# Layer-1 attention reciprocals: the path from the SBUF columns to the DRAM scratch, with its buffers and semaphores

A Trainium2 kernel in raw Bass, reviewed for correctness before it was run.

## The reference

~~~python
import numpy as np
import jax
import jax.numpy as jnp
def _softmax(x, axis=-1):
    return jax.nn.softmax(x, axis=axis)
def _gelu(x):
    return jax.nn.gelu(x, approximate=True)
def _silu(x):
    return jax.nn.silu(x)
def _sigmoid(x):
    return jax.nn.sigmoid(x)
def _layernorm(x, axis=-1, eps=1e-05):
    m = jnp.mean(x, axis=axis, keepdims=True)
    v = jnp.var(x, axis=axis, keepdims=True)
    return (x - m) / jnp.sqrt(v + eps)
def _scatter_add(tgt, idx, src, axis=0):
    return tgt.at[idx].add(src)
def _segment_sum(src, seg, n):
    return jax.ops.segment_sum(src, seg, n)
kernel_name = 'mk_gnn_ffn_d1_gnn_r8_9b7e7c'
def setup_inputs(seed: int=0):
    np.random.seed(seed)
    _w = jnp.asarray
    def _rec_inputs():
        import jax
        import jax.numpy as jnp
        _gk = jax.random.key(seed)
        x = -0.0001126 + 1 * jax.random.normal(jax.random.fold_in(_gk, 1), (1250, 768), jnp.float32)
        _s = jax.random.randint(jax.random.fold_in(_gk, 2), (10000,), 0, 1250, jnp.int32)
        _d = jax.random.randint(jax.random.fold_in(_gk, 3), (10000,), 0, 1250, jnp.int32)
        _loop = jnp.arange(1250, dtype=jnp.int32)
        src = jnp.concatenate([_s, _d, _loop])
        dst = jnp.concatenate([_d, _s, _loop])
        _o = jnp.argsort(dst, stable=True)
        src = src[_o]
        dst = dst[_o]
        return (x, src, dst)
    x, src, dst = _rec_inputs()
    def _L0_gnn_setup():
        import jax, jax.numpy as jnp
        import numpy as np
        N_NODES = 1250
        NEG_SLOPE = 0.2
        EPS = 1e-16
        def gat_layer(x, W, att_src, att_dst, bias, src, dst, heads, out_ch, concat):
            n = x.shape[0]
            h = (x @ W.T).reshape(n, heads, out_ch)
            a_src = jnp.einsum('nhc,hc->nh', h, att_src)
            a_dst = jnp.einsum('nhc,hc->nh', h, att_dst)
            e = a_src[src] + a_dst[dst]
            e = jax.nn.leaky_relu(e, NEG_SLOPE)
            m = jax.ops.segment_max(e, dst, num_segments=n)
            ex = jnp.exp(e - m[dst])
            denom = jax.ops.segment_sum(ex, dst, num_segments=n)
            alpha = ex / (denom[dst] + EPS)
            msg = alpha[:, :, None] * h[src]
            out = jax.ops.segment_sum(msg, dst, num_segments=n)
            if concat:
                out = out.reshape(n, heads * out_ch)
            else:
                out = out.mean(axis=1)
            return out + bias
        key = jax.random.key(seed)
        ks = jax.random.split(key, 12)
        x = jax.random.normal(ks[0], (N_NODES, 768), dtype=jnp.float32)
        edge_index = jax.random.randint(ks[1], (2, 20000), 0, N_NODES, dtype=jnp.int64)
        s1 = 1.0 / np.sqrt(768.0)
        W1 = jax.random.normal(ks[2], (8 * 128, 768), dtype=jnp.float32) * s1
        att_src1 = jax.random.normal(ks[3], (8, 128), dtype=jnp.float32) * (1.0 / np.sqrt(128.0))
        att_dst1 = jax.random.normal(ks[4], (8, 128), dtype=jnp.float32) * (1.0 / np.sqrt(128.0))
        b1 = jnp.zeros((8 * 128,), dtype=jnp.float32)
        s2 = 1.0 / np.sqrt(1024.0)
        W2 = jax.random.normal(ks[5], (1 * 768, 1024), dtype=jnp.float32) * s2
        att_src2 = jax.random.normal(ks[6], (1, 768), dtype=jnp.float32) * (1.0 / np.sqrt(768.0))
        att_dst2 = jax.random.normal(ks[7], (1, 768), dtype=jnp.float32) * (1.0 / np.sqrt(768.0))
        b2 = jnp.zeros((768,), dtype=jnp.float32)
        return {'x': x, 'edge_index': edge_index, 'W1': W1, 'att_src1': att_src1, 'att_dst1': att_dst1, 'b1': b1, 'W2': W2, 'att_src2': att_src2, 'att_dst2': att_dst2, 'b2': b2}
    _L0_gnn_all = _L0_gnn_setup()
    _L0_gnn_in = {k: v for k, v in _L0_gnn_all.items() if k in ('W1', 'att_src1', 'att_dst1', 'b1', 'W2', 'att_src2', 'att_dst2', 'b2')}
    del _L0_gnn_all
    def _L0_ffn_setup():
        import jax, jax.numpy as jnp
        import numpy as np
        ATOM = {'vm': 0, 'im': 1, 'cm': 2, 'sc': 3, 'cc': 4}
        TASK_PAIRS = [('vm', 'sc'), ('vm', 'cc'), ('im', 'sc'), ('im', 'cc'), ('cm', 'sc'), ('cm', 'cc')]
        SRC_IDX = np.array([[ATOM[l], ATOM[r]] for l, r in TASK_PAIRS], dtype=np.int32)
        DST_IDX = np.array([[ATOM[r], ATOM[l]] for l, r in TASK_PAIRS], dtype=np.int32)
        NCLS = 6
        NATOMS = 5
        def _l2norm(x, eps=1e-12):
            return x / jnp.clip(jnp.linalg.norm(x, axis=-1, keepdims=True), eps)
        key = jax.random.key(seed)
        ks = jax.random.split(key, 12)
        B, NPATCH, D, H = (64, 197, 768, 384)
        std = 0.02
        x = jax.random.normal(ks[0], (B, NCLS + NPATCH, D), dtype=jnp.float32)
        fc1_w = jax.random.normal(ks[1], (H, D), dtype=jnp.float32) * std
        fc1_b = jnp.zeros((H,), jnp.float32)
        fc2_w = jax.random.normal(ks[2], (D, H), dtype=jnp.float32) * std
        fc2_b = jnp.zeros((D,), jnp.float32)
        gate_pair = jax.random.normal(ks[3], (NCLS, 2, D), dtype=jnp.float32) * std
        atom_in_w = jax.random.normal(ks[4], (NATOMS, H, D), dtype=jnp.float32) * std
        atom_in_b = jax.random.normal(ks[5], (NATOMS, H), dtype=jnp.float32) * std
        atom_out_w = jax.random.normal(ks[6], (NATOMS, D, H), dtype=jnp.float32) * std
        atom_out_b = jax.random.normal(ks[7], (NATOMS, D), dtype=jnp.float32) * std
        balance_bias = jnp.zeros((NCLS, 2), jnp.float32)
        return {'x': x, 'fc1_w': fc1_w, 'fc1_b': fc1_b, 'fc2_w': fc2_w, 'fc2_b': fc2_b, 'gate_pair': gate_pair, 'atom_in_w': atom_in_w, 'atom_in_b': atom_in_b, 'atom_out_w': atom_out_w, 'atom_out_b': atom_out_b, 'balance_bias': balance_bias}
    _L0_ffn_all = _L0_ffn_setup()
    _L0_ffn_in = {k: v for k, v in _L0_ffn_all.items() if k in ('fc1_w', 'fc1_b', 'fc2_w', 'fc2_b', 'gate_pair', 'atom_in_w', 'atom_in_b', 'atom_out_w', 'atom_out_b', 'balance_bias')}
    del _L0_ffn_all
    return {'x': x, 'src': src, 'dst': dst, 'L0_gnn_W1': _L0_gnn_in['W1'], 'L0_gnn_att_src1': _L0_gnn_in['att_src1'], 'L0_gnn_att_dst1': _L0_gnn_in['att_dst1'], 'L0_gnn_b1': _L0_gnn_in['b1'], 'L0_gnn_W2': _L0_gnn_in['W2'], 'L0_gnn_att_src2': _L0_gnn_in['att_src2'], 'L0_gnn_att_dst2': _L0_gnn_in['att_dst2'], 'L0_gnn_b2': _L0_gnn_in['b2'], 'L0_ffn_fc1_w': _L0_ffn_in['fc1_w'], 'L0_ffn_fc1_b': _L0_ffn_in['fc1_b'], 'L0_ffn_fc2_w': _L0_ffn_in['fc2_w'], 'L0_ffn_fc2_b': _L0_ffn_in['fc2_b'], 'L0_ffn_gate_pair': _L0_ffn_in['gate_pair'], 'L0_ffn_atom_in_w': _L0_ffn_in['atom_in_w'], 'L0_ffn_atom_in_b': _L0_ffn_in['atom_in_b'], 'L0_ffn_atom_out_w': _L0_ffn_in['atom_out_w'], 'L0_ffn_atom_out_b': _L0_ffn_in['atom_out_b'], 'L0_ffn_balance_bias': _L0_ffn_in['balance_bias']}
def reference(x, src, dst, L0_gnn_W1, L0_gnn_att_src1, L0_gnn_att_dst1, L0_gnn_b1, L0_gnn_W2, L0_gnn_att_src2, L0_gnn_att_dst2, L0_gnn_b2, L0_ffn_fc1_w, L0_ffn_fc1_b, L0_ffn_fc2_w, L0_ffn_fc2_b, L0_ffn_gate_pair, L0_ffn_atom_in_w, L0_ffn_atom_in_b, L0_ffn_atom_out_w, L0_ffn_atom_out_b, L0_ffn_balance_bias):
    import jax
    import jax.numpy as jnp
    def _L0_gnn_ref(x, edge_index, W1, att_src1, att_dst1, b1, W2, att_src2, att_dst2, b2):
        import jax, jax.numpy as jnp
        import numpy as np
        N_NODES = 1250
        NEG_SLOPE = 0.2
        EPS = 1e-16
        def gat_layer(x, W, att_src, att_dst, bias, src, dst, heads, out_ch, concat):
            n = x.shape[0]
            h = (x @ W.T).reshape(n, heads, out_ch)
            a_src = jnp.einsum('nhc,hc->nh', h, att_src)
            a_dst = jnp.einsum('nhc,hc->nh', h, att_dst)
            e = a_src[src] + a_dst[dst]
            e = jax.nn.leaky_relu(e, NEG_SLOPE)
            m = jax.ops.segment_max(e, dst, num_segments=n)
            ex = jnp.exp(e - m[dst])
            denom = jax.ops.segment_sum(ex, dst, num_segments=n)
            alpha = ex / (denom[dst] + EPS)
            msg = alpha[:, :, None] * h[src]
            out = jax.ops.segment_sum(msg, dst, num_segments=n)
            if concat:
                out = out.reshape(n, heads * out_ch)
            else:
                out = out.mean(axis=1)
            return out + bias
        src, dst = (edge_index[0], edge_index[1])
        h = gat_layer(x, W1, att_src1, att_dst1, b1, src, dst, heads=8, out_ch=128, concat=True)
        h = jax.nn.relu(h)
        out = gat_layer(h, W2, att_src2, att_dst2, b2, src, dst, heads=1, out_ch=768, concat=True)
        return out
    def _L0_ffn_ref(x, fc1_w, fc1_b, fc2_w, fc2_b, gate_pair, atom_in_w, atom_in_b, atom_out_w, atom_out_b, balance_bias):
        import jax, jax.numpy as jnp
        import numpy as np
        ATOM = {'vm': 0, 'im': 1, 'cm': 2, 'sc': 3, 'cc': 4}
        TASK_PAIRS = [('vm', 'sc'), ('vm', 'cc'), ('im', 'sc'), ('im', 'cc'), ('cm', 'sc'), ('cm', 'cc')]
        SRC_IDX = np.array([[ATOM[l], ATOM[r]] for l, r in TASK_PAIRS], dtype=np.int32)
        DST_IDX = np.array([[ATOM[r], ATOM[l]] for l, r in TASK_PAIRS], dtype=np.int32)
        NCLS = 6
        NATOMS = 5
        def _l2norm(x, eps=1e-12):
            return x / jnp.clip(jnp.linalg.norm(x, axis=-1, keepdims=True), eps)
        src = jnp.asarray(SRC_IDX)
        dst = jnp.asarray(DST_IDX)
        D = x.shape[-1]
        H = atom_in_w.shape[1]
        cls_tokens = x[:, :NCLS]
        patch_tokens = x[:, NCLS:]
        patch_out = jax.nn.gelu(patch_tokens @ fc1_w.T + fc1_b, approximate=False) @ fc2_w.T + fc2_b
        gate_in = _l2norm(cls_tokens.astype(jnp.float32))
        gate_w = _l2norm(gate_pair.astype(jnp.float32))
        gate_logits = jnp.einsum('bnd,nrd->bnr', gate_in, gate_w) + balance_bias[None]
        route_probs = jax.nn.softmax(gate_logits, axis=-1)
        chosen_route = jnp.argmax(route_probs, axis=-1)
        hid_all = jax.nn.gelu(jnp.einsum('bnd,ahd->bnah', cls_tokens, atom_in_w) + atom_in_b[None, None], approximate=False)
        sh_pair = hid_all[:, jnp.arange(NCLS)[:, None], src, :]
        route_out_w = atom_out_w[dst.reshape(-1)].reshape(NCLS, 2, D, H)
        route_candidates = jnp.einsum('bnrh,nrdh->bnrd', sh_pair, route_out_w) + atom_out_b[dst][None]
        chosen_w = jnp.take_along_axis(route_probs, chosen_route[..., None], axis=-1)
        chosen_cand = jnp.take_along_axis(route_candidates, chosen_route[:, :, None, None], axis=2)[:, :, 0]
        cls_out = chosen_cand * chosen_w.astype(chosen_cand.dtype)
        return jnp.concatenate([cls_out, patch_out], axis=1)
    edge_index = jnp.stack([src, dst])
    x = x + _L0_gnn_ref(_layernorm(x, axis=-1), edge_index, L0_gnn_W1, L0_gnn_att_src1, L0_gnn_att_dst1, L0_gnn_b1, L0_gnn_W2, L0_gnn_att_src2, L0_gnn_att_dst2, L0_gnn_b2)
    x = x + _L0_ffn_ref(_layernorm(x, axis=-1)[None], L0_ffn_fc1_w, L0_ffn_fc1_b, L0_ffn_fc2_w, L0_ffn_fc2_b, L0_ffn_gate_pair, L0_ffn_atom_in_w, L0_ffn_atom_in_b, L0_ffn_atom_out_w, L0_ffn_atom_out_b, L0_ffn_balance_bias)[0]
    return x
_drawn_inputs = setup_inputs
def setup_inputs(seed=0):
    import zlib
    import numpy as np
    out = dict(_drawn_inputs(seed))
    spreads = {'L0_gnn_b1': (0.0, 0.1),
     'L0_gnn_b2': (0.0, 0.1),
     'L0_ffn_fc1_b': (0.0, 0.334),
     'L0_ffn_fc2_b': (0.0, 0.1),
     'L0_ffn_balance_bias': (0.0, 0.8)}
    factors = {'L0_gnn_att_dst1': 5.077,
     'L0_gnn_att_src2': 7.814,
     'L0_gnn_att_dst2': 64.0,
     'L0_ffn_gate_pair': 64.0,
     'L0_ffn_atom_in_w': 8.0,
     'L0_ffn_atom_in_b': 30.805,
     'L0_ffn_atom_out_w': 8.0,
     'L0_ffn_atom_out_b': 64.0}
    for name, (base, spread) in spreads.items():
        noise = np.random.default_rng([zlib.crc32(name.encode()), seed]).standard_normal(out[name].shape)
        drawn = base * np.exp(spread * noise) if base else spread * noise
        out[name] = jnp.asarray(drawn.astype(out[name].dtype))
    for name, factor in factors.items():
        out[name] = (out[name] * factor).astype(out[name].dtype)
    return out
~~~

## The kernel before

This version passed the check below.

Parts that the change does not touch are left out, as marked.

~~~python
from contextlib import ExitStack
import concourse.bass as bass
from concourse import mybir
F32 = mybir.dt.float32
F32R = mybir.dt.float32r
F16 = mybir.dt.float16
I32 = mybir.dt.int32
ACT = mybir.ActivationFunctionType
ALU = mybir.AluOpType
RMAX = bass.bass_isa.ReduceOp.max
N, D = 1250, 768
H, C = 8, 128
HC = H * C
FH = 384
NE = 21250
NP = 125
NT = N // NP
NG = NT // 2
GW = 2 * NP
CE = 125
NCH = NE // CE
NS = NCH // 2
SUB = 5
NW = NT * SUB
WD = N // NW
TRIP = 3
VISIT = 2 * TRIP - 1
NTRIP = (NCH + VISIT - 1) // VISIT
COLS = 2 * NCH + 4
CLOSE = 16
KD, KC, KF = D // 128, HC // 128, FH // 128
HALF = D // 2
NCLS, NATOM = 6, 5
TOK = 32
QW = D // 4
UNIT0, PIECE = 256, 128
UNITS = [range(0, 8), range(8, NATOM * KF)]
SLOPE = 0.2
EPS = 1e-16
LN_EPS = 1e-5
NORM_EPS = 1e-12
FLOOR = -1e29
FIRST = 8 * NP
FUSED = NT - 2
CENTRED = range(0, FUSED)
ROWT = FUSED - 1
ROWN = ROWT * NP
WH = HC + 2 * H
THIRDS = ((6, 0, 352), (7, 352, 704), (5, 704, WH))
HALVES = ((6, 0, 512), (7, 512, HC))
LOGIT0 = HC - 704
TURNED = 256
CUT = 112
ROWS = ((0, CUT), (CUT, NP))
TWO = 16 * len(ROWS)
TBANK = [0, 1, 6, 7, 5]
FIRST_TBANK = [0, 1, 2, 3, 5]
T5BANK = [[0, 1, 4, 5, 6]] + [[0, 1, 3, 0, 1]] * (NG - 1)
YBANK = [0, 1, 6]
COLUMN0 = 256
ATOM_SRC = [(0, 3), (0, 4), (1, 3), (1, 4), (2, 3), (2, 4)]
def ds(start, size):
    return bass.ds(start, size)
def alone(engine):
    engine.nop(nofuse=True)
def freed(engine, semaphore, value):
    if not (isinstance(value, int) and value <= 0):
        engine.wait_ge(semaphore, value)
def at(hh, k, lag):
    kk = k - lag
    return (kk // NG) % 2, kk % NG, 2 * NG * hh + kk, 2 * hh + kk // NG
# ... lines 72 to 75 left out
def gnn_ffn_kernel(nc, x, src_cols, dst_cols, dst_rows, W1, W1T, as1T, ad1T, b1c, W2, W2T, as2T, ad2T,
                   b2, fc1T, fc1b, fc2T, fc2b, gate_pair, atom_inT, atom_inb, atom_outT, atom_outb,
                   balance, out):
    h1_d = nc.dram_tensor("h1_scratch", (N, HC), F32).ap()
    row_d = nc.dram_tensor("src_logit_rows", (H, 2, N), F32).ap()
    lc_d = nc.dram_tensor("log_count_scratch", (N, N), F32).ap()
    rden_d = nc.dram_tensor("reciprocal_scratch", (H, N), F32).ap()
    ctx = ExitStack()
    with ctx:
        def sb(name, shape, dt=F32, where=ctx):
            return where.enter_context(nc.sbuf_tensor(name, shape, dt))
        def sem(name):
            return ctx.enter_context(nc.semaphore(name))
# ... lines 89 to 168 left out
        LC = sb("LC", [NP, NT, N])
# ... lines 170 to 197 left out
        rows1 = sb("rows1", [H, 2, N], F32, p1)
        tile_rows = [sb(f"tile_rows{p}", [2 * H, NP], F32, p1) for p in range(2)]
        cols = [sb(f"cols{p}", [NP, 2 * H], F32, p1) for p in range(2)]
        p1.close()
        p3 = ExitStack()
        asb = [sb("asb0", [128, 2, N], F32, p3), None]
        L = [sb(f"L{r}", [NP, N], F32, p3) for r in range(4)]
        asb[1] = sb("asb1", [128, 2, N], F32, p3)
        nadh = [sb(f"nadh{q}", [NP, NT], F32, p3) for q in range(2)]
        mx = [sb(f"mx{q}", [NP, NT], F32, p3) for q in range(2)]
        nm = [sb(f"nm{q}", [NP, NT], F32, p3) for q in range(2)]
        den = [sb(f"den{q}", [NP, NT], F32, p3) for q in range(2)]
        dn = [sb(f"dn{q}", [NP, NT], F32, p3) for q in range(2)]
        rden = [sb(f"rden{q}", [NP, NT], F32, p3) for q in range(2)]
        h1s = [sb(f"h1s{q}", [NP, NT, C], F32, p3) for q in range(2)]
        rrow = sb("rrow", [NT, H, NP + 3], F32, p3)
        wrow2 = sb("wrow2", [2, HC], F32, p3)
        pad3 = sb("pad3", [128, 4064], F32, p3)
        PT = [sb(f"PT{s}", [NP, NT, GW], F32, p3) for s in range(2)]
        hT = sb("hT", [C, H, N], F32, p3)
        p3.close()
        p4 = ExitStack()
        w2_ctx = ExitStack()
        w2_hi = sb("w2_hi", [128, KC, D + 2], F32R, w2_ctx)
        w2_ctx.close()
        x2 = [sb(f"x2_{j}", [NP, D], F32, p4) for j in range(2)]
        fc1_sb = sb("fc1_sb", [128, KD, FH], F32, p4)
        fc2_sb = sb("fc2_sb", [128, KF, D], F32, p4)
        pad5 = sb("pad5", [128, 16], F32, p4)
        hi_ctx = ExitStack()
        h1Tt_hi = [sb(f"h1Tt_hi{p}", [C, H, NP], F32R, hi_ctx) for p in range(2)]
# ... lines 229 to 266 left out
        bank = [ctx.enter_context(nc.psum_tensor(f"bank{b}", [128, 512], F32)) for b in range(8)]
# ... lines 268 to 283 left out
        span_step, span_turned, edge_step, plan_ready = (
            sem(n) for n in ("span_step", "span_turned", "edge_step", "plan_ready"))
        plan_step, g16_set = sem("plan_step"), sem("g16_set")
        hot_ready = [sem(f"hot_ready{w}") for w in range(SUB)]
        hot_used = [sem(f"hot_used{w}") for w in range(SUB)]
        cnt_full, ln_done, lc_done = (sem(n) for n in ("cnt_full", "ln_done", "lc_done"))
        lc_in = [sem(f"lc_in{g}") for g in range(NG)]
        lc_stored = [sem(f"lc_stored{p}") for p in range(2)]
        nmr_ready, asb_first = sem("nmr_ready"), sem("asb_first")
        as1c_out, row1_full, row1_out = sem("as1c_out"), sem("row1_full"), sem("row1_out")
        head_first = sem("head_first")
        head_in = [sem(f"head_in{q}") for q in range(2)]
        asb_in = [sem(f"asb_in{q}") for q in range(2)]
        nadh_done, stt_done, max_done, nm_ready = (sem(n) for n in ("nadh_done", "stt_done", "max_done", "nm_ready"))
        exp_done, tb_full, tb_evac, agg_done = (sem(n) for n in ("exp_done", "tb_full", "tb_evac", "agg_done"))
        dn_done, rden_ready, rden_turned, rden_rows = (
            sem(n) for n in ("dn_done", "rden_ready", "rden_turned", "rden_rows"))
        agg_out, rden_stored, scaled, relu_done = (sem(n) for n in ("agg_out", "rden_stored", "scaled", "relu_done"))
        rd_in = [sem(f"rd_in{p}") for p in range(2)]
        tile_ready, h2_full, h2a_done, h2b_done = (sem(n) for n in ("tile_ready", "h2_full", "h2a_done", "h2b_done"))
        row_full, row_out = sem("row_full"), sem("row_out")
        lct_in, bo_in, t5_high = sem("lct_in"), sem("bo_in"), sem("t5_high")
        stt5, max5, nm5_ready, exp5 = sem("stt5"), sem("max5"), sem("nm5_ready"), sem("exp5")
        t5_full, t5_evac, y_full, y_evac = sem("t5_full"), sem("t5_evac"), sem("y_full"), sem("y_evac")
        dn5_done, rden5_done, agg5 = sem("dn5_done"), sem("rden5_done"), sem("agg5")
        x5_in, xb_done = sem("x5_in"), sem("xb_done")
        x2_done = [sem(f"x2_done{j}") for j in range(2)]
        ln_step, y_ready = sem("ln_step"), sem("y_ready")
        x2f_done = [sem(f"x2f_done{j}") for j in range(2)]
        hid_full, gelu_done, ffn_full = sem("hid_full"), sem("gelu_done"), sem("ffn_full")
        out_done = [sem(f"out_done{j}") for j in range(2)]
        out_stored = [sem(f"out_stored{j}") for j in range(2)]
# ... lines 316 to 327 left out
        def _(sp):
# ... lines 329 to 365 left out
            def load_features(q, h):
                for a, b in ROWS:
                    sp.dma_start(h1s[q][a:b, :, :], h1_d[:, ds(h * C, C)].rearrange("(s p) c -> p s c", p=NP)[a:b, :, :]
                                 ).then_inc(head_in[q], 16)
            def load_logits(q, h):
                row = row_d[ds(h, 1), :, :].rearrange("a b n -> a (b n)")
                sp.dma_start(asb[q][:, :, :].rearrange("p b n -> p (b n)"), row.to_broadcast([128, 2 * N])
                             ).then_inc(asb_in[q], 16)
# ... lines 374 to 385 left out
            sp.wait_ge(h1_stored[0], TWO * NG)
            for a, b in ROWS:
                sp.dma_start(h1s[0][a:b, 8, :], h1_d[FIRST:FIRST + NP, 0:C][a:b, :]).then_inc(head_first, 16)
            store_lc(9)
            load_lc(8)
            for p in range(2):
                sp.wait_ge(h1_stored[p], TWO * NG)
            load_lc(9)
            sp.wait_ge(rows_stored, 32)
            sp.wait_ge(xt_full, NT)
            load_logits(1, 1)
            load_features(1, 1)
            sp.wait_ge(wattp, 1)
            for k in range(KD):
                load_w2n(k)
            def store_reciprocals(h):
                sp.wait_ge(rden_rows, h + 1)
                sp.dma_start(rden_d[ds(h, 1), :].rearrange("a (t n) -> (a t) n", t=NT),
                             rrow[:, ds(h, 1), 0:NP].rearrange("t a n -> t (a n)")).then_inc(rden_stored, 16)
            with sp.Fori(0, H // 2 - 1) as hh:
                for q in range(2):
                    sp.wait_ge(stt_done, NT * (2 * hh + q) + NT)
                    load_logits(q, 2 * hh + q + 2)
                    store_reciprocals(2 * hh + q)
                    sp.wait_ge(agg_done, NG * (2 * hh + q) + NG)
                    load_features(q, 2 * hh + q + 2)
            sp.wait_ge(wattp, 3)
            sp.dma_start(w2_sb[:, :, 0:D], W2T.rearrange("(k p) n -> p k n", p=128)).then_inc(w2_in, 16)
            def load_reciprocals(t):
                if t >= 2:
                    sp.wait_ge(scaled, t - 1)
                sp.dma_start(rdT[t % 2][:, :, :], rden_d.rearrange("(a h) n -> a h n", a=1)[:, :, t * NP:(t + 1) * NP]
                             .to_broadcast([C, H, NP])).then_inc(rd_in[t % 2], 16)
            for h in range(H - 2, H):
                store_reciprocals(h)
            sp.wait_ge(max_done, NT * H)
            sp.wait_ge(rden_stored, 16 * H)
            for t in range(2):
                load_reciprocals(t)
            sp.wait_ge(agg_done, NG * H)
            sp.wait_ge(agg_out, NG * H)
            for p in range(2):
                sp.wait_ge(lc_stored[p], TWO * NG)
            def lc_load(n):
                if n > 0:
                    sp.wait_ge(max5, n)
                for a, b in ROWS:
                    sp.dma_start(LCt[a:b, :], lc_d[n * NP + a:n * NP + b, :]).then_inc(lct_in, 16)
            def out_store(i, j):
                first = NCLS if i == j == 0 else 0
# ... lines 436 to 500 left out
        def _(pool):
            pool.memset(ident[:, :], 0.0).then_inc(consts_made, 1)
            pool.wait_ge(consts_made, 1)
            pool.affine_select(out=ident[:, :], in_=ident[:, :], compare_op=ALU.not_equal, fill=1.0,
                               base=0, pattern=[[-1, 128]], channel_multiplier=1).then_inc(consts_made, 1)
            pool.memset(zeros16[:, :], 0.0).then_inc(consts_made, 1)
            pool.memset(tiny[:, :], 2.0 ** -60).then_inc(consts_made, 1)
            pool.iota(tlo[:, :], pattern=[[WD, NW]], base=0, channel_multiplier=0,
                      allow_small_or_imprecise_dtypes=True).then_inc(consts_made, 1)
            pool.iota(cidx[:, 0, :], pattern=[[-1, 2]], base=NCH, channel_multiplier=-2,
                      allow_small_or_imprecise_dtypes=True).then_inc(consts_made, 1)
            pool.iota(cidx[:, 1, :], pattern=[[1, 2]], base=1, channel_multiplier=2,
                      allow_small_or_imprecise_dtypes=True).then_inc(consts_made, 1)
            for w in range(SUB):
                pool.memset(sixteens[:, w:w + 1], float(16 ** w)).then_inc(consts_made, 1)
            for j in range(2):
                pool.iota(iota2[:, :, j], pattern=[[1, SUB * NP]], base=0, channel_multiplier=0,
                          allow_small_or_imprecise_dtypes=True).then_inc(consts_made, 1)
            pool.memset(powers[:, 0:1], -0.5).then_inc(powers_set, 1)
            pool.memset(powers[:, 1:4], 0.5).then_inc(powers_set, 1)
            def scale_by_sums(t):
# ... lines 522 to 525 left out
                pool.tensor_tensor(rstd[:, t:t + 1], var[p][:, :], powers[:, 0:1], ALU.pow).then_inc(rstd_ready, 1)
                if t not in CENTRED:
                    pool.wait_ge(rstd_ready, 2 * t + 1)
                    pool.wait_ge(xn_ready, 1)
# ... lines 530 to 579 left out
        def _(act):
# ... lines 581 to 674 left out
            for k in range(KD):
                act.wait_ge(w1_in[k // 2], 16)
                act.copy(w1_hi[:, k, 0:HC], w1_sb[:, k, 0:HC]).then_inc(w1_hi_done, 1)
            means(1)
            centre(1)
# ... lines 680 to 690 left out
            for i in range(2, NT):
# ... lines 692 to 709 left out
                if i in (2, 3, 5, 6):
                    log_counts({2: 2, 3: 3, 5: 6, 6: 7}[i])
            def exp(hh, k, first=False, last=False):
                if last:
                    return
                q, g, n, h = at(hh, k, 0)
                act.wait_ge(nm_ready, n + 1)
                for j in range(2):
                    r, t = (2 * k + j) % 4, 2 * g + j
                    e = act.activation(L[r][:, :], L[r][:, :], ACT.Exp, bias=nm[q][:, t:t + 1], scale=1.0,
                                       accum_out=den[q][:, t:t + 1])
                e.then_inc(exp_done, 1)
            def evac(hh, k, first=False, last=False):
                lag = 1
                if (first and k < lag) or (last and k - lag >= 2 * NG):
                    return
                q, g, n, h = at(hh, k, lag)
                for b in range(5):
                    act.wait_ge(tb_full, NG * n + b + 1)
                    if b == 0 and not (first and k - lag < 2):
                        act.wait_ge(agg_done, n + -1)
                    act.copy(PT[(k - lag) % 2][:, 2 * b:2 * b + 2, :],
                             bank[turned_bank(first, k - lag, b)][0:NP, 0:2 * GW].rearrange("p (s n) -> p s n", s=2)
                             ).then_inc(tb_evac, 1)
            def rows_out_of(hh, k, first=False, last=False):
                lag = 1
                if (first and k < lag) or (last and k - lag >= 2 * NG):
                    return
                q, g, n, h = at(hh, k, lag)
                if g < NG - 1:
                    return
                act.wait_ge(rden_turned, h + 1)
                act.copy(rrow[:, ds(h, 1), 0:NP].rearrange("t a n -> t (a n)"), bank[4][0:NT, 0:NP]).then_inc(rden_rows, 1)
            def sums_out(hh, k, first=False, last=False):
                lag = 3
                if (first and k < lag) or (last and k - lag >= 2 * NG):
                    return
                q, g, n, h = at(hh, k, lag)
                if first and k == lag:
                    for p in range(2):
                        act.wait_ge(h1_stored[p], TWO * NG)
                    act.wait_ge(rows_stored, 32)
                act.wait_ge(agg_done, n + 1)
                act.copy(hT[:, ds(h, 1), g * GW:(g + 1) * GW].rearrange("c h n -> c (h n)"),
                         bank[2 + (k - lag) % 2][:, 0:GW]).then_inc(agg_out, 1)
            def step(hh, k, **at_end):
                evac(hh, k, **at_end)
                exp(hh, k, **at_end)
                rows_out_of(hh, k, **at_end)
                sums_out(hh, k, **at_end)
            for k in range(2 * NG):
                step(0, k, first=True)
                if k == 1:
                    features_out(NT - 1)
                    store_h1(NT - 1)
            with act.Fori(1, H // 2) as hh:
                for k in range(2 * NG):
                    step(hh, k)
            step(H // 2 - 1, 2 * NG, last=True)
            act.wait_ge(w2_in, 16)
            act.wait_ge(watt_done, 6)
            act.wait_ge(tb_full, NG * NG * H)
            act.wait_ge(stt_done, NT * H)
            def w2_higher(ks):
                for k in ks:
                    act.copy(w2_hi[:, k, :], w2_sb[:, k, :]).then_inc(w2_hi_done, 1)
            def finish(p, i):
                act.wait_ge(scaled, 2 * i + (p + 1))
                for h in range(H):
                    part = hT[:, h:h + 1, ds((2 * i + p) * NP, NP)].rearrange("c h n -> c (h n)")
                    r = act.activation(part, part, ACT.Relu, bias=b1_sb[:, h:h + 1], scale=1.0)
                r.then_inc(relu_done, 1)
            def tile_of_hT(p, i):
                freed(act, h2_full, 2 * i + (p - 1))
                act.wait_ge(relu_done, 2 * i + (p + 1))
                alone(act)
                act.copy(h1Tt_hi[p][:, :, :], hT[:, :, ds((2 * i + p) * NP, NP)]).then_inc(tile_ready, 1)
            def h2_out(p, i):
                act.wait_ge(h2_full, 2 * i + (p + 1))
                for b in range(2):
                    c = act.copy(h2_hi[:, ds(2 * i + p, 1), b * HALF:(b + 1) * HALF].rearrange("p t n -> p (t n)"),
                                 bank[2 * p + b][0:NP, 0:HALF])
                c.then_inc(h2a_done, 1)
            w2_higher(range(0, KC // 2))
            step(H // 2 - 1, 2 * NG + 1, last=True)
            w2_higher(range(KC // 2, KC))
            act.wait_ge(bias_in, 16 * 2)
            finish(0, 0)
            tile_of_hT(0, 0)
            step(H // 2 - 1, 2 * NG + 2, last=True)
            finish(1, 0)
            tile_of_hT(1, 0)
# ... lines 802 to 811 left out
            def exp_5(n):
                j = n % 2
                act.wait_ge(nm5_ready, n + 1)
                act.activation(L5[j][:, :], L5[j][:, :], ACT.Exp, bias=nm5[:, j:j + 1], scale=1.0,
                               accum_out=den5[:, j:j + 1]).then_inc(exp5, 1)
            def evac_5(i, first=False):
                for b in range(5):
                    act.wait_ge(t5_full, 5 * i + b + 1)
                    if b == 0 and not first:
                        act.wait_ge(agg5, 2 * i)
                    act.copy(PT5_hi[:, 2 * b:2 * b + 2, :],
                             bank[T5BANK[i][b]][0:NP, 0:2 * GW].rearrange("p (s n) -> p s n", s=2)).then_inc(t5_high, 1)
            def ffn_5(i, tokens=False):
                for c in range(3):
                    act.wait_ge(y_full, 3 * i + c + 1)
                    act.copy(yT[:, 2 * c:2 * c + 2, :, :], bank[YBANK[c]][:, 0:2 * GW]
                             .rearrange("p (k j n) -> p k j n", k=2, j=2)).then_inc(y_evac, 1)
                if tokens:
                    act.wait_ge(y_evac, 3)
                    act.copy(tokT[:, :, :], yT[:, :, 0, 0:TOK]).then_inc(tokT_done, 1)
                for m in range(KF):
                    if m != 1:
# ... lines 834 to 838 left out
            def units_out(part):
                for c in range(0, len(UNITS[part]), 4):
                    rows, at0 = TOK * min(4, len(UNITS[part]) - c), c // 4 * PIECE
                    last = act.copy(pre[0:rows, at0:at0 + PIECE], bank[7][0:rows, UNIT0 + at0:UNIT0 + at0 + PIECE])
                last.then_inc(pre_done, 1)
            def hidden_of_atoms(part):
# ... lines 845 to 853 left out
            h2_out(1, NG - 1)
            evac_5(0, first=True)
            exp_5(2)
            exp_5(3)
            evac_5(1)
            ffn_5(0, tokens=True)
            units_out(0)
            act.wait_ge(cls_in, 16 * 3)
# ... lines 862 to 882 left out
        def _(pe):
# ... lines 884 to 886 left out
            def spans_turned():
                pe.wait_ge(consts_made, 2)
                keep_busy(26)
                pe.wait_ge(span_step, 6)
                pe.transpose(bank[2][0:2 * NW, 0:NS], vv[:, :], ident[0:NS, 0:NS]).then_inc(span_turned, 1)
                keep_busy(8)
                pe.wait_ge(span_step, 7)
# ... lines 894 to 904 left out
            def count_edges(t, plan_of_t):
# ... lines 906 to 924 left out
                pe.matmul(bank[0][0:NP, 0:CLOSE], zeros16[:, 0:NP],
                          iota2[:, :, :].rearrange("p r j -> p (r j)")[:, 0:CLOSE],
                          start=False, stop=True, skip_group_check=True).then_inc(cnt_full, 1)
            def turn(t):
                pe.wait_ge(xn_ready, t + 1)
# ... lines 930 to 1041 left out
            for k in range(KD):
                mm = pe.transpose(bank[5][:, 256 + 2 * H * k:256 + 2 * H * (k + 1)], wrow1[:, k * 128:(k + 1) * 128],
                                  ident[0:2 * H, 0:2 * H])
            mm.then_inc(wattp, 1)
            products(1, parts=(1,), pieces=THIRDS[:1])
# ... lines 1047 to 1065 left out
            products(NT - 1, parts=(0, 1))
            def turn_bank(hh, k, b, first=False, last=False):
                lag = 1
                if (first and k < lag) or (last and k - lag >= 2 * NG):
                    return
                q, g, n, h = at(hh, k, lag)
                if b == 0:
                    pe.wait_ge(exp_done, n + 1)
                if first and k == lag and b == 3:
                    pe.wait_ge(row1_out, 1)
                if first and k == lag + 1 and b == 2:
                    pe.wait_ge(h1_out, NT)
                if b == 0 and not (first and k == lag):
                    pe.wait_ge(tb_evac, NG * n)
                if first and b == 4:
# ... lines 1081 to 1084 left out
                for s in range(2):
                    for j in range(2):
                        mm = pe.transpose(bank[turned_bank(first, k - lag, b)][0:NP, (2 * s + j) * NP:(2 * s + j + 1) * NP],
                                          L[(2 * (k - lag) + j) % 4][:, (2 * b + s) * NP:(2 * b + s + 1) * NP],
                                          ident[0:NP, 0:NP])
                mm.then_inc(tb_full, 1)
            def aggregate(hh, k, b, first=False, last=False):
                lag = 2
                if (first and k < lag) or (last and k - lag >= 2 * NG):
                    return
                q, g, n, h = at(hh, k, lag)
                if b == 0:
                    pe.wait_ge(tb_evac, NG * n + NG)
                    if first and k == lag:
                        pe.wait_ge(head_first, 2 * TWO)
                    elif g == 0:
                        pe.wait_ge(head_in[q], TWO * (hh + 1))
                    if not (first and k - lag < 2):
                        pe.wait_ge(agg_out, n + -1)
                if first and k == lag and b == 4:
                    pe.wait_ge(head_in[q], TWO * (hh + 1))
                for s in range(2 * b, 2 * b + 2):
                    mm = pe.matmul(bank[2 + (k - lag) % 2][:, 0:GW], h1s[q][:, s, :], PT[(k - lag) % 2][:, s, :],
                                   start=(s == 0), stop=(s == NT - 1))
                if b == 4:
                    mm.then_inc(agg_done, 1)
            def turn_reciprocals(hh, k, first=False, last=False):
                lag = 1
                if (first and k < lag) or (last and k - lag >= 2 * NG):
                    return
                q, g, n, h = at(hh, k, lag)
                if g < NG - 1:
                    return
                pe.wait_ge(rden_ready, h + 1)
                if not (first and q == 0):
                    pe.wait_ge(rden_rows, h)
                pe.transpose(bank[4][0:NT, 0:NP], rden[q][:, :], ident[0:NP, 0:NP]).then_inc(rden_turned, 1)
            def step(hh, k, **at_end):
                for b in range(5):
                    turn_bank(hh, k, b, **at_end)
                turn_reciprocals(hh, k, **at_end)
                for b in range(5):
                    aggregate(hh, k, b, **at_end)
            pe.wait_ge(ln_done, NT)
            for k in range(2 * NG):
                if k == 6:
                    pe.wait_ge(w2n_in, 16 * KD)
                    pe.wait_ge(att_in, 16 * 2)
                    pe.wait_ge(tb_evac, NG * (k - 1))
                    for m in range(KD):
                        for c in range(4):
                            mm = pe.matmul(bank[5][32 * c:32 * c + 2, 0:256], att2[:, :, m], w2n_sb[:, m, c * 256:(c + 1) * 256],
                                           start=(m == 0), stop=(m == KD - 1))
                    mm.then_inc(wattp, 1)
                if k == 8:
                    pe.wait_ge(tb_evac, NG * (k - 1))
                    for c in range(KC):
                        mm = pe.transpose(bank[5][:, 2 * c:2 * (c + 1)], wrow2[:, c * 128:(c + 1) * 128],
                                          ident[0:2, 0:2])
                    mm.then_inc(wattp, 1)
                step(0, k, first=True)
                if k == 1:
                    products(NT - 1, parts=(2,))
            with pe.Fori(1, H // 2) as hh:
                for k in range(2 * NG):
                    step(hh, k)
            for k in range(2 * NG, 2 * NG + 2):
                step(H // 2 - 1, k, last=True)
            pe.wait_ge(rden_rows, H)
            pe.wait_ge(tb_evac, NG * NG * H)
            def second_features(p, i):
                pe.wait_ge(tile_ready, 2 * i + (p + 1))
                freed(pe, h2a_done, 2 * i + (p - 1))
                freed(pe, h2b_done, 2 * i + (p - 1))
                for part, (rows, weights, split) in enumerate(((h1Tt_hi, w2_hi, w2_hi_done), (h1Tt_hi, w2_lo, w2_lo_done),
                                                               (h1Tt_lo, w2_hi, None))):
                    if part == 2:
                        pe.wait_ge(tile_lo_done, 2 * i + (p + 1))
                    for k in range(KC):
                        if part < 2 and p == 0 and isinstance(i, int) and i == 0:
                            pe.wait_ge(split, k + 1)
                        for b, (c0, w) in enumerate(((0, HALF), (HALF, HALF + 2))):
                            mm = pe.matmul(bank[2 * p + b][0:NP, 0:w], rows[p][:, k, :], weights[:, k, c0:c0 + w],
                                           start=(part == 0 and k == 0), stop=(part == 2 and k == KC - 1))
                mm.then_inc(h2_full, 1)
            def spread_logits(p, i):
                pe.wait_ge(h2b_done, 2 * i + (p + 1))
                freed(pe, row_out, 2 * i + (p - 1))
                pe.transpose(bank[4 + p][0:NP, 0:NP], as2c[p][:, 0:1].to_broadcast([NP, NP]), ident[0:NP, 0:NP]
                             ).then_inc(row_full, 1)
            second_features(0, 0)
# ... lines 1176 to 1195 left out
            def turn_5(i, b):
# ... lines 1197 to 1211 left out
                for s in range(2):
                    for j in range(2):
                        mm = pe.transpose(bank[T5BANK[i][b]][0:NP, (2 * s + j) * NP:(2 * s + j + 1) * NP],
                                          L5[j][:, (2 * b + s) * NP:(2 * b + s + 1) * NP], ident[0:NP, 0:NP])
                mm.then_inc(t5_full, 1)
            def turn_units(part):
                pe.wait_ge(pre_done, part + 1)
                for c in range(0, len(UNITS[part]), 4):
                    rows, at0 = TOK * min(4, len(UNITS[part]) - c), c // 4 * PIECE
                    mm = pe.transpose(bank[c // 4][:, 0:rows], pre[0:rows, at0:at0 + PIECE],
                                      ident[0:rows, 0:rows])
                mm.then_inc(units_turned, 1)
            TERMS = {"hh": (PT5_hi, h2_hi), "hl": (PT5_hi, h2_lo), "lh": (PT5_lo, h2_hi)}
            def add_5(i, j, b, term, sources):
                rows, features = TERMS[term]
                for s in sources:
                    if j == 0 and b == 0 and s % 2 == 0 and term != "hl":
                        pe.wait_ge(t5_high if term == "hh" else t5_evac, 5 * i + s // 2 + 1)
                    mm = pe.matmul(bank[2 + 2 * j + b][0:NP, 0:HALF], rows[:, s, j * NP:(j + 1) * NP],
                                   features[:, s, b * HALF:(b + 1) * HALF], start=(term == "hh" and s == 0),
                                   stop=(term == "lh" and s == NT - 1))
                return mm
            def first_half_5(i):
                if i == 0:
# ... lines 1236 to 1262 left out
            def turn_y(i):
                pe.wait_ge(y_ready, 2 * i + 2)
                for c in range(3):
# ... lines 1266 to 1271 left out
                    for kk in range(2):
                        for j in range(2):
                            k = 2 * c + kk
                            mm = pe.transpose(bank[YBANK[c]][:, (2 * kk + j) * NP:(2 * kk + j + 1) * NP],
                                              y5[j][:, k * 128:(k + 1) * 128], ident[0:NP, 0:NP])
                    mm.then_inc(y_full, 1)
            def atom_units(part):
# ... lines 1279 to 1359 left out
        def _(dve):
# ... lines 1361 to 1601 left out
                row_last(j)
            dve.wait_ge(row1_out, 2)
            dve.wait_ge(logit_done, NT - FUSED)
            dve.wait_ge(cnt_full, NT)
            dve.wait_ge(xt_full, NT)
            def reciprocals(hh, k, first=False, last=False):
                lag = 1
                if (first and k < lag) or (last and k - lag >= 2 * NG):
                    return
                q, g, n, h = at(hh, k, lag)
                if g < NG - 1:
                    return
                dve.wait_ge(exp_done, n + 1)
                dve.tensor_scalar(dn[q][:, :], den[q][:, :], EPS, None, ALU.add).then_inc(dn_done, 1)
                dve.wait_ge(dn_done, h + 1)
                dve.reciprocal(rden[q][:, :], dn[q][:, :]).then_inc(rden_ready, 1)
            def logits(hh, k, first=False, last=False):
                if last:
                    return
                q, g, n, h = at(hh, k, 0)
                if g == 0:
                    if first and k == 0:
                        dve.wait_ge(asb_first, 16)
                    else:
                        dve.wait_ge(asb_in[q], 16 * (hh + q))
                    dve.tensor_copy(nadh[q][:, :], nad1[:, ds(h, 1), :].rearrange("p h t -> p (h t)")
                                    ).then_inc(nadh_done, 1)
                    dve.wait_ge(nadh_done, h + 1)
                for j in range(2):
                    r, t = (2 * k + j) % 4, 2 * g + j
                    if not (first and k < 2):
                        dve.wait_ge(tb_full, NG * n + -NG)
                    elif k == 1:
# ... lines 1635 to 1648 left out
                dve.tensor_scalar(nm[q][:, 2 * g:2 * g + 2], mx[q][:, 2 * g:2 * g + 2], FLOOR, -1.0,
                                  ALU.max, ALU.mult).then_inc(nm_ready, 1)
            def step(hh, k, **at_end):
                logits(hh, k, **at_end)
                if at_end.get("first") and k == 6:
                    wrow2_out()
                if at_end.get("first") and k == 8:
                    watt2_out()
            for k in range(2 * NG):
                step(0, k, first=True)
                if k == 0:
                    rows_lower(NT - 1)
# ... lines 1661 to 1669 left out
            def scale(p, i):
                dve.wait_ge(rd_in[p], 16 * i + 16)
                dve.wait_ge(agg_out, NG * (H - 1) + 1 + i)
                part = hT[:, :, ds((2 * i + p) * NP, NP)]
                dve.tensor_tensor(part, part, rdT[p][:, :, :], ALU.mult).then_inc(scaled, 1)
            reciprocals(H // 2 - 1, 2 * NG, last=True)
            w2_lower(range(0, KC - 2))
            scale(0, 0)
# ... lines 1678 to 1681 left out
            def h2_out(p, i):
# ... lines 1683 to 1685 left out
                dve.tensor_copy(as2c[p][:, :], last[0:NP, HALF:HALF + 1])
                dve.tensor_scalar(nad2[:, ds(t, 1)], last[0:NP, HALF + 1:HALF + 2], SLOPE - 1.0, None, ALU.mult)
                for b in range(2):
                    c = slice(b * HALF, (b + 1) * HALF)
                    s = dve.tensor_tensor(h2_lo[:, ds(t, 1), c].rearrange("p t n -> p (t n)"), bank[2 * p + b][0:NP, 0:HALF],
                                          h2_hi[:, ds(t, 1), c].rearrange("p t n -> p (t n)").bitcast(F32), ALU.subtract)
                s.then_inc(h2b_done, 1)
            def row_of(source, count, start, width):
                dve.wait_ge(row_full, count)
                dve.tensor_copy(asb2[:, 0, ds(start, width)], source[0:NP, 0:width])
                dve.tensor_scalar(asb2[:, 1, ds(start, width)], source[0:NP, 0:width], SLOPE, None, ALU.mult
                                  ).then_inc(row_out, 1)
            def tile_row(p, i):
                row_of(bank[4 + p], 2 * i + (p + 1), (2 * i + p) * NP, NP)
            def tile_lower(p, i):
                dve.wait_ge(tile_ready, 2 * i + (p + 1))
                dve.tensor_tensor(h1Tt_lo[p][:, :, :], hT[:, :, ds((2 * i + p) * NP, NP)],
                                  h1Tt_hi[p][:, :, :].bitcast(F32), ALU.subtract).then_inc(tile_lo_done, 1)
            tile_lower(0, 0)
# ... lines 1705 to 1734 left out
            def logits_5(n):
# ... lines 1736 to 1748 left out
                dve.tensor_scalar(nm5[:, j:j + 1], mx5[:, j:j + 1], FLOOR, -1.0, ALU.max, ALU.mult).then_inc(nm5_ready, 1)
            def norm_5(i, j, first=False):
                n = 3 * (2 * i + j)
                dve.wait_ge(agg5, 2 * i + (j + 1))
# ... lines 1753 to 1886 left out
def kernel(**inputs):
# ... lines 1888 to 1920 left out
    for name, value in fed.items():
        value = np.ascontiguousarray(value)
        arrays[f"in_{name}"] = value
        args.append(nc.dram_tensor(f"in_{name}", value.shape, mybir.dt.from_np(value.dtype), kind="ExternalInput").ap())
    out = nc.dram_tensor("out_0", (N, D), F32, kind="ExternalOutput").ap()
# ... lines 1926 to 1929 left out
~~~

## The change

The change takes the transposition of each head's softmax reciprocals off TensorE and ScalarE. The SP queue stores the `[NP, NT]` columns of `rden[q]` straight into `rden_d` with a transposing access pattern, so `turn_reciprocals`, `rows_out_of`, `rrow` and two semaphores go away. `pad2` keeps the SBUF layout as it was. VectorE now waits for the store from two heads earlier before it writes `rden[q]` again.

~~~diff
--- before.py
+++ after.py
@@ -209,9 +209,9 @@
         den = [sb(f"den{q}", [NP, NT], F32, p3) for q in range(2)]
         dn = [sb(f"dn{q}", [NP, NT], F32, p3) for q in range(2)]
         rden = [sb(f"rden{q}", [NP, NT], F32, p3) for q in range(2)]
         h1s = [sb(f"h1s{q}", [NP, NT, C], F32, p3) for q in range(2)]
-        rrow = sb("rrow", [NT, H, NP + 3], F32, p3)
+        pad2 = sb("pad2", [128, H * (NP + 3)], F32, p3)
         wrow2 = sb("wrow2", [2, HC], F32, p3)
         pad3 = sb("pad3", [128, 4064], F32, p3)
         PT = [sb(f"PT{s}", [NP, NT, GW], F32, p3) for s in range(2)]
         hT = sb("hT", [C, H, N], F32, p3)
@@ -295,10 +295,9 @@
         head_in = [sem(f"head_in{q}") for q in range(2)]
         asb_in = [sem(f"asb_in{q}") for q in range(2)]
         nadh_done, stt_done, max_done, nm_ready = (sem(n) for n in ("nadh_done", "stt_done", "max_done", "nm_ready"))
         exp_done, tb_full, tb_evac, agg_done = (sem(n) for n in ("exp_done", "tb_full", "tb_evac", "agg_done"))
-        dn_done, rden_ready, rden_turned, rden_rows = (
-            sem(n) for n in ("dn_done", "rden_ready", "rden_turned", "rden_rows"))
+        dn_done, rden_ready = sem("dn_done"), sem("rden_ready")
         agg_out, rden_stored, scaled, relu_done = (sem(n) for n in ("agg_out", "rden_stored", "scaled", "relu_done"))
         rd_in = [sem(f"rd_in{p}") for p in range(2)]
         tile_ready, h2_full, h2a_done, h2b_done = (sem(n) for n in ("tile_ready", "h2_full", "h2a_done", "h2b_done"))
         row_full, row_out = sem("row_full"), sem("row_out")
@@ -397,17 +396,17 @@
             load_features(1, 1)
             sp.wait_ge(wattp, 1)
             for k in range(KD):
                 load_w2n(k)
-            def store_reciprocals(h):
-                sp.wait_ge(rden_rows, h + 1)
-                sp.dma_start(rden_d[ds(h, 1), :].rearrange("a (t n) -> (a t) n", t=NT),
-                             rrow[:, ds(h, 1), 0:NP].rearrange("t a n -> t (a n)")).then_inc(rden_stored, 16)
+            def store_reciprocals(h, q):
+                sp.wait_ge(rden_ready, h + 1)
+                sp.dma_start(rden_d[ds(h, 1), :].rearrange("a (t n) -> n (a t)", t=NT), rden[q][:, :],
+                             allow_slow_non_contiguous=True).then_inc(rden_stored, 16)
             with sp.Fori(0, H // 2 - 1) as hh:
                 for q in range(2):
                     sp.wait_ge(stt_done, NT * (2 * hh + q) + NT)
                     load_logits(q, 2 * hh + q + 2)
-                    store_reciprocals(2 * hh + q)
+                    store_reciprocals(2 * hh + q, q)
                     sp.wait_ge(agg_done, NG * (2 * hh + q) + NG)
                     load_features(q, 2 * hh + q + 2)
             sp.wait_ge(wattp, 3)
             sp.dma_start(w2_sb[:, :, 0:D], W2T.rearrange("(k p) n -> p k n", p=128)).then_inc(w2_in, 16)
@@ -416,9 +415,9 @@
                     sp.wait_ge(scaled, t - 1)
                 sp.dma_start(rdT[t % 2][:, :, :], rden_d.rearrange("(a h) n -> a h n", a=1)[:, :, t * NP:(t + 1) * NP]
                              .to_broadcast([C, H, NP])).then_inc(rd_in[t % 2], 16)
             for h in range(H - 2, H):
-                store_reciprocals(h)
+                store_reciprocals(h, h % 2)
             sp.wait_ge(max_done, NT * H)
             sp.wait_ge(rden_stored, 16 * H)
             for t in range(2):
                 load_reciprocals(t)
@@ -730,17 +729,8 @@
                         act.wait_ge(agg_done, n + -1)
                     act.copy(PT[(k - lag) % 2][:, 2 * b:2 * b + 2, :],
                              bank[turned_bank(first, k - lag, b)][0:NP, 0:2 * GW].rearrange("p (s n) -> p s n", s=2)
                              ).then_inc(tb_evac, 1)
-            def rows_out_of(hh, k, first=False, last=False):
-                lag = 1
-                if (first and k < lag) or (last and k - lag >= 2 * NG):
-                    return
-                q, g, n, h = at(hh, k, lag)
-                if g < NG - 1:
-                    return
-                act.wait_ge(rden_turned, h + 1)
-                act.copy(rrow[:, ds(h, 1), 0:NP].rearrange("t a n -> t (a n)"), bank[4][0:NT, 0:NP]).then_inc(rden_rows, 1)
             def sums_out(hh, k, first=False, last=False):
                 lag = 3
                 if (first and k < lag) or (last and k - lag >= 2 * NG):
                     return
@@ -754,9 +744,8 @@
                          bank[2 + (k - lag) % 2][:, 0:GW]).then_inc(agg_out, 1)
             def step(hh, k, **at_end):
                 evac(hh, k, **at_end)
                 exp(hh, k, **at_end)
-                rows_out_of(hh, k, **at_end)
                 sums_out(hh, k, **at_end)
             for k in range(2 * NG):
                 step(0, k, first=True)
                 if k == 1:
@@ -1107,23 +1096,11 @@
                     mm = pe.matmul(bank[2 + (k - lag) % 2][:, 0:GW], h1s[q][:, s, :], PT[(k - lag) % 2][:, s, :],
                                    start=(s == 0), stop=(s == NT - 1))
                 if b == 4:
                     mm.then_inc(agg_done, 1)
-            def turn_reciprocals(hh, k, first=False, last=False):
-                lag = 1
-                if (first and k < lag) or (last and k - lag >= 2 * NG):
-                    return
-                q, g, n, h = at(hh, k, lag)
-                if g < NG - 1:
-                    return
-                pe.wait_ge(rden_ready, h + 1)
-                if not (first and q == 0):
-                    pe.wait_ge(rden_rows, h)
-                pe.transpose(bank[4][0:NT, 0:NP], rden[q][:, :], ident[0:NP, 0:NP]).then_inc(rden_turned, 1)
             def step(hh, k, **at_end):
                 for b in range(5):
                     turn_bank(hh, k, b, **at_end)
-                turn_reciprocals(hh, k, **at_end)
                 for b in range(5):
                     aggregate(hh, k, b, **at_end)
             pe.wait_ge(ln_done, NT)
             for k in range(2 * NG):
@@ -1149,9 +1126,8 @@
                 for k in range(2 * NG):
                     step(hh, k)
             for k in range(2 * NG, 2 * NG + 2):
                 step(H // 2 - 1, k, last=True)
-            pe.wait_ge(rden_rows, H)
             pe.wait_ge(tb_evac, NG * NG * H)
             def second_features(p, i):
                 pe.wait_ge(tile_ready, 2 * i + (p + 1))
                 freed(pe, h2a_done, 2 * i + (p - 1))
@@ -1613,8 +1589,10 @@
                     return
                 dve.wait_ge(exp_done, n + 1)
                 dve.tensor_scalar(dn[q][:, :], den[q][:, :], EPS, None, ALU.add).then_inc(dn_done, 1)
                 dve.wait_ge(dn_done, h + 1)
+                if not first:
+                    dve.wait_ge(rden_stored, 16 * (h + -1))
                 dve.reciprocal(rden[q][:, :], dn[q][:, :]).then_inc(rden_ready, 1)
             def logits(hh, k, first=False, last=False):
                 if last:
                     return
~~~

## The check

The check is the build for the chip, then a run in the instruction-level simulator with its race detector on. The run must end, and the outputs must be finite and agree with the reference within bounds. The ways it can end:

A. it passes
B. a data race: two accesses to the same memory (SBUF, PSUM or DRAM) that nothing orders, a PSUM bank conflict among them
C. a semaphore race: a wait that different increments can meet, or an increment or clear that is not ordered with a wait and can change what the wait sees
D. deadlock or hang: instructions wait on each other for ever, whether the build finds the cycle, the simulator stops, or the run times out
E. NaN or inf turns up in an output or on the way
F. wrong values: finite, but they differ from the reference by more than the check allows
G. a read of memory that was never written or still holds another tile's data, or an access out of bounds
H. the build refuses the kernel: no space, an operand or instruction that the hardware rules do not allow, or a check of the builder such as low-precision accumulation
I. the chip stops the program with an error

## The review, before the run

**Reuse of `rden[q]` (most at risk).** VectorE writes the buffer with `dve.reciprocal(rden[q][:, :], dn[q][:, :])`. The reader used to be a PE transpose and is now an SP DMA. For head h the write must follow store h-2, and the guard is `dve.wait_ge(rden_stored, 16 * (h + -1))`. The count is right if stores complete one after another: stores 0..h-2 give 16(h-1).

The doubt is whether store h-1 can also be counting at that moment. It needs `sp.wait_ge(rden_ready, h + 1)` with its own h, which reciprocal h-1 satisfies. Reciprocal h-1 waited only for 16(h-2), that is stores 0..h-3. Between the two stores SP waits on `agg_done`, `stt_done` and `rden_ready`, and none of these implies that store h-2 has landed.

With h=2 the wait is for 16. Store 1 may be outstanding, and 32 increments are possible. Increments of store 1 can therefore help meet a wait meant for store 0. The same holds for h=3..7.

The Trainium skill's page "DMA: Bandwidth & Descriptors" says completion on one issuing engine is not FIFO, and asks for one semaphore per in-flight slot. It also says HWDGE posts 16-k increments at once. Both outer dims here are 125, so k=5 and 11 arrive immediately. Two outstanding stores give 22, which is above 16 before any data has moved.

The rest of the kernel splits such semaphores: `lc_stored[p]`, `h1_stored[p]`, `rd_in[p]`, `head_in[q]`, `asb_in[q]`, `out_stored[j]`. Before the change `rden_stored` was waited on only at its total, `16 * H`, which is unambiguous. The intermediate wait is new, and it is the line that deserves the least trust. At roughly tens of microseconds per head the stores would not overlap in practice, so values should be right. A detector that works from ordering rather than timing can still object.

**Counts and deadlock.** There are six stores in `Fori(0, H // 2 - 1)` and two after it, 128 increments in all, which matches `16 * H`. In the peeled trip only head 0 reaches `reciprocals`, without a wait. Head 1 runs at hh=1, k=0 and waits for 0. Head 7 waits for 96, which is stores 0..5. Store h-2 on SP depends only on earlier heads, so no cycle appears.

**Layout and shapes.** `"a (t n) -> n (a t)"` gives [125, 10] with steps 1 and 125, so element (n, t) lands at t·125+n, as before. The source is [125, 10]. Each engine gets about 250 four-byte descriptors, far below the 65,535 limit. The transfer is slow but legal, given `allow_slow_non_contiguous=True`.

**DRAM read after write.** `load_reciprocals` still follows `sp.wait_ge(rden_stored, 16 * H)`, and every element of `rden_d` is written.

**Bank 4.** Its only use in this loop is gone. `spread_logits` writes it much later, behind `h2b_done`. The removed `pe.wait_ge(rden_rows, H)` guarded just that bank.

**Ordering lost with `rden_rows`.** `den[q]` is still protected, because `nm_ready` for head h+2 follows the `dn` read on VectorE. `w2_higher` still waits for all of `tb_full` and `stt_done`. Any later writer over `rden` that follows `scale` is ordered through `rd_in`. `w2_lower` runs before `scale` and its placement is not shown, so a small chance of a data race remains there.

**SBUF.** `pad2` has 1024 floats, the same 4096 bytes as `rrow`, so offsets do not move.

**Numerics.** The reciprocals are the same fp32 values, and the PE identity pass is simply removed.

Chances: A 0.29, B 0.09, C 0.53, D 0.02, E 0.01, F 0.01, G 0.01, H 0.03, I 0.01.

Forecast: C

## The result

The version failed with a semaphore race.

~~~text
SemaphoreRace: DVE (I-9095) waits for semaphore $186 rden_stored >= 16, which can be met by SP (I-185) (incremented it to 16) and also by SP (I-218) (incremented it to 32): on hardware the wait may pass after either.
~~~

## The repair

A later version passed the same check. Against the failing version:

~~~diff
--- before.py
+++ after.py
@@ -202,21 +202,21 @@
         p3 = ExitStack()
         asb = [sb("asb0", [128, 2, N], F32, p3), None]
         L = [sb(f"L{r}", [NP, N], F32, p3) for r in range(4)]
         asb[1] = sb("asb1", [128, 2, N], F32, p3)
         nadh = [sb(f"nadh{q}", [NP, NT], F32, p3) for q in range(2)]
         mx = [sb(f"mx{q}", [NP, NT], F32, p3) for q in range(2)]
         nm = [sb(f"nm{q}", [NP, NT], F32, p3) for q in range(2)]
         den = [sb(f"den{q}", [NP, NT], F32, p3) for q in range(2)]
         dn = [sb(f"dn{q}", [NP, NT], F32, p3) for q in range(2)]
-        rden = [sb(f"rden{q}", [NP, NT], F32, p3) for q in range(2)]
+        rden = sb("rden", [NP, H, NT], F32, p3)
         h1s = [sb(f"h1s{q}", [NP, NT, C], F32, p3) for q in range(2)]
-        pad2 = sb("pad2", [128, H * (NP + 3)], F32, p3)
+        pad2 = sb("pad2", [128, H * (NP + 3) - (H - 2) * NT], F32, p3)
         wrow2 = sb("wrow2", [2, HC], F32, p3)
         pad3 = sb("pad3", [128, 4064], F32, p3)
         PT = [sb(f"PT{s}", [NP, NT, GW], F32, p3) for s in range(2)]
         hT = sb("hT", [C, H, N], F32, p3)
         p3.close()
         p4 = ExitStack()
         w2_ctx = ExitStack()
         w2_hi = sb("w2_hi", [128, KC, D + 2], F32R, w2_ctx)
         w2_ctx.close()
@@ -393,19 +393,19 @@
             sp.wait_ge(rows_stored, 32)
             sp.wait_ge(xt_full, NT)
             load_logits(1, 1)
             load_features(1, 1)
             sp.wait_ge(wattp, 1)
             for k in range(KD):
                 load_w2n(k)
             def store_reciprocals(h, q):
                 sp.wait_ge(rden_ready, h + 1)
-                sp.dma_start(rden_d[ds(h, 1), :].rearrange("a (t n) -> n (a t)", t=NT), rden[q][:, :],
+                sp.dma_start(rden_d[ds(h, 1), :].rearrange("a (t n) -> n (a t)", t=NT), rden[:, ds(h, 1), :].rearrange("p a t -> p (a t)"),
                              allow_slow_non_contiguous=True).then_inc(rden_stored, 16)
             with sp.Fori(0, H // 2 - 1) as hh:
                 for q in range(2):
                     sp.wait_ge(stt_done, NT * (2 * hh + q) + NT)
                     load_logits(q, 2 * hh + q + 2)
                     store_reciprocals(2 * hh + q, q)
                     sp.wait_ge(agg_done, NG * (2 * hh + q) + NG)
                     load_features(q, 2 * hh + q + 2)
             sp.wait_ge(wattp, 3)
@@ -1584,21 +1584,19 @@
                 lag = 1
                 if (first and k < lag) or (last and k - lag >= 2 * NG):
                     return
                 q, g, n, h = at(hh, k, lag)
                 if g < NG - 1:
                     return
                 dve.wait_ge(exp_done, n + 1)
                 dve.tensor_scalar(dn[q][:, :], den[q][:, :], EPS, None, ALU.add).then_inc(dn_done, 1)
                 dve.wait_ge(dn_done, h + 1)
-                if not first:
-                    dve.wait_ge(rden_stored, 16 * (h + -1))
-                dve.reciprocal(rden[q][:, :], dn[q][:, :]).then_inc(rden_ready, 1)
+                dve.reciprocal(rden[:, ds(h, 1), :].rearrange("p a t -> p (a t)"), dn[q][:, :]).then_inc(rden_ready, 1)
             def logits(hh, k, first=False, last=False):
                 if last:
                     return
                 q, g, n, h = at(hh, k, 0)
                 if g == 0:
                     if first and k == 0:
                         dve.wait_ge(asb_first, 16)
                     else:
                         dve.wait_ge(asb_in[q], 16 * (hh + q))
~~~

## Which parts matter

Each of these was run through the same check:

- only the part of the repair at lines 211 to 213 (from `rden = [sb(f"rden{q}", [NP, NT], F32, p3) for q in range(2)]`) of the failing version: was refused by the build ("AssertionError: in_.size() = 80, out.size() = 1250 in_.shape = (8, 10), out.shape = (125, 10) /   line 1904, in kernel: gnn_ffn_kernel(nc, *args, out) /   line 326, in gnn_ffn_kernel: @block.sync")
- the repair without its part at lines 402 to 402 (from `sp.dma_start(rden_d[ds(h, 1), :].rearrange("a (t n) -> n (a t)", t=NT)`) of the failing version: was refused by the build ("AssertionError: in_.size() = 80, out.size() = 1250 in_.shape = (8, 10), out.shape = (125, 10) /   line 1902, in kernel: gnn_ffn_kernel(nc, *args, out) /   line 326, in gnn_ffn_kernel: @block.sync")
- the repair without its part at lines 1593 to 1595 (from `if not first:`) of the failing version: was refused by the build ("AssertionError: reciprocal partition size mismatch: AP[0] has 8 partitions, AP[1] has 125 partitions /   line 1636, in _: step(0, k, first=True) /   line 1630, in step: logits(hh, k, **at_end)")

## Why

**The fault.** The change lets an SP DMA read `rden[q]` directly and guards the next write with an intermediate wait on a semaphore shared by all the stores:

`dve.wait_ge(rden_stored, 16 * (h + -1))`

Every store, for either `q`, ends in `.then_inc(rden_stored, 16)`. The wait is meant to say that stores 0 to h-2 are complete. That holds only if store h-1 cannot count towards it, and nothing prevents that.

**The order of events.** In `reciprocals`, `at` is called with lag 1 and only `g == NG - 1` goes on.

- In the peeled steps that happens at k=5, for head 0, without a wait on `rden_stored`.
- At hh=1, k=0, `kk` is -1, so h=1 and the wait is for 0. It passes at once.
- At hh=1, k=5, `kk` is 4, so h=2 and the wait is for 16. This is the `>= 16` of the message.

SP issues store 0 at hh=0, q=0, and store 1 at hh=0, q=1. Store 1 needs `sp.wait_ge(rden_ready, h + 1)` with h=1, which reciprocal 1 satisfies. Reciprocal 1 stands before the wait for 16 in VectorE's program and itself waited for 0.

Between the two stores SP also waits on `agg_done` and `stt_done`. SP does not wait on `rden_stored` there. So the increments of both stores count as unordered with the wait when VectorE reaches it.

The semaphore takes its increments only from the stores, so the first brings it to 16 and the second to 32. These are the message's I-185 and I-218. Either can meet `>= 16`, so the wait does not prove that store 0, the reader of `rden[0]`, has finished.

The arithmetic has the same shape for each later head. At h=7 the wait is for 96, stores 0 to 5, while store 6 may be outstanding. The tool printed only the first case.

**The repair.** `rden = sb("rden", [NP, H, NT], F32, p3)` gives each head its own `NT` columns. The store reads `rden[:, ds(h, 1), :]` and the reciprocal writes the same slice. No slice is written twice in the layer, so no store has to finish before a later reciprocal, and the wait is deleted.

This is a cure, because the hazard that the wait guarded no longer exists. The remaining wait, `sp.wait_ge(rden_stored, 16 * H)`, is for the total of eight stores. Only all of them together can meet it.

`pad2` loses `(H - 2) * NT` = 60 floats because `rden` grows from 20 to 80 floats per partition. It keeps the sum at 1044. It takes no part in the ordering. The parameter `q` of `store_reciprocals` is left unused.

**What the part runs show.** All three were refused by the build. With the new tensor, an old `rden[q][:, :]` picks one partition and gives shape (8, 10), which does not fit a 125-partition operand. The runs show that the declaration and its two uses must change together. They do not separate deletion of the wait from the change of buffer.

**Not settled.** Deleting only the wait would, by reading, remove this message (not run). Two semaphores, one per `q`, would also be unambiguous: store h on a parity cannot be issued before reciprocal h, which has waited for store h-2. The final wait would then have to cover both (not run).

## On a chip

The Trainium skill's "DMA: Bandwidth & Descriptors" says that an HWDGE copy on k engines posts 16-k increments at once, and with an outer size of 125 (k=5) two outstanding stores would already give 22; but before the wait for 16 VectorE has waited on `asb_in[1]` for `load_logits(1, 3)`, which SP issues behind store 0, and the same page says that each engine's increment lands only after its earlier writes, so store 0 has finished reading `rden[0]` before reciprocal 2 overwrites it.

## The review in hindsight

The review was right in both letter and cause. The deciding step was to ask whether store h-1 may already be counting when VectorE waits for store h-2. It traced `sp.wait_ge(rden_ready, h + 1)` back to reciprocal h-1, which had waited only for 16(h-2). It then checked SP's waits between the two stores and found none on `rden_stored`.

It worked this out at h=2, with the wait for 16 and the two increments to 32. That is exactly the pair the tool names. It also noted that the old kernel waited on `rden_stored` only at `16 * H`, so the intermediate wait was new. Comparing with the neighbours split by parity, such as `rd_in[p]`, supported the same point.

It did not let the likely timing ("the stores would not overlap in practice") talk it out of the forecast. No real flaw shows in the part that mattered.

## What to carry to other kernels

When a change adds a wait for part of a DMA semaphore's count, list every DMA that can be outstanding at that wait. If a later one on the same semaphore may have been issued without its issuer being ordered, directly or through other engines, after the counted ones or after that wait, the count does not say which one finished, even when the totals match. A wait for the total of all increments the semaphore will ever take does not have this ambiguity, since only all of them together can reach it. Giving each use its own buffer slice, as the repair here did, takes away the rewrite that the intermediate wait guarded; check that whatever reuses that memory later is still ordered after the DMAs that read it.
